# A change to a kernel

A Trainium2 kernel in Tile for eight cores. Each change is traced through the code before it is run; then its result is given, and at the end why.

## The inputs

From the reference program:

~~~python
kernel_name = 'mk_flamingo_gated_d1_seqx_r4_1cbab5'
~~~

The reference program's inputs, by name, type and shape, before any split over the cores:

~~~text
x: bfloat16 [2, 1024, 256]
ctx_1024: bfloat16 [2, 64, 256]
g_xattn: bfloat16 [1]
g_ffn: bfloat16 [1]
L0_xattn_Wq: bfloat16 [256, 1024]
L0_xattn_Wk: bfloat16 [256, 1024]
L0_xattn_Wv: bfloat16 [256, 1024]
L0_xattn_Wo: bfloat16 [1024, 256]
L0_xattn_bo: bfloat16 [256]
L0_ffn_gate_w: bfloat16 [256, 8]
L0_ffn_w1: bfloat16 [8, 256, 1024]
L0_ffn_b1: bfloat16 [8, 1024]
L0_ffn_w2: bfloat16 [8, 1024, 256]
L0_ffn_b2: bfloat16 [8, 256]
~~~

## The kernel

This version passes the check below.

~~~python
from contextlib import ExitStack
from concourse import mybir
import concourse.bass as bass
from concourse.libnrt import CoreAddress, get_dma_mask_from_physical, logical_to_physical_core_id
from concourse.masks import make_identity
BF = mybir.dt.bfloat16
F32 = mybir.dt.float32
U32 = mybir.dt.uint32
AF = mybir.ActivationFunctionType
ALU = mybir.AluOpType
AX = mybir.AxisListType
WF = 768
def input_shard_spec():
    return {"x": ("core_a", ("core_b", "hbm"), None), "ctx_1024": ("core_a", None, None)}
def nth_engine(mask, n):
    return [1 << i for i in range(16) if mask >> i & 1][n]
def kernel(tc, ins, outs):
    nc = tc.nc
    V, S, P, T = nc.vector, nc.scalar, nc.gpsimd, nc.tensor
    with (
        tc.sbuf_pool(name="sb", bufs=1) as sb,
        tc.psum_pool(name="ps", bufs=8) as ps,
        nc.allow_low_precision(reason="bf16 probabilities and residual"),
        tc.manual_schedule(),
        ExitStack() as stack,
    ):
        n_ps = [0]
        def bank(dt=F32):
            n_ps[0] += 1
            return ps.tile([128, 512 if dt == F32 else 1024], dt, tag="bank", name=f"bank{n_ps[0]}")
        def tile(shape, dt, name):
            return sb.tile(shape, dt, name=name)
        xt = tile([128, 2, 256], BF, "xt")
        ctx = tile([64, 256], BF, "ctx")
        wq = tile([128, 2, 1024], BF, "wq")
        wk = tile([128, 2, 1024], BF, "wk")
        wv = tile([128, 2, 1024], BF, "wv")
        wo = tile([128, 8, 256], BF, "wo")
        qsrc = ins["L0_xattn_Wq"].rearrange("(c p) f -> p c f", p=128)
        nc.sync.dma_start(out=xt[:], in_=ins["x"].rearrange("o (t p) d -> p (o t) d", p=128))
        S.dma_start(out=ctx[:], in_=ins["ctx_1024"].rearrange("o k d -> (o k) d"))
        nc.sync.dma_start(out=wk[:], in_=ins["L0_xattn_Wk"].rearrange("(c p) f -> p c f", p=128))
        nc.sync.dma_start(out=wq[:, :, 0:512], in_=qsrc[:, :, 0:512])
        nc.sync.dma_start(out=wq[:, :, 512:1024], in_=qsrc[:, :, 512:1024])
        gx = tile([128, 2], BF, "gx")
        nc.sync.dma_start(out=gx[:, 0:1], in_=ins["g_xattn"][:].unsqueeze(0).broadcast_to([128, 1]))
        nc.sync.dma_start(out=wv[:], in_=ins["L0_xattn_Wv"].rearrange("(c p) f -> p c f", p=128))
        nc.sync.dma_start(out=wo[:], in_=ins["L0_xattn_Wo"].rearrange("(c p) f -> p c f", p=128))
        nc.sync.dma_start(out=gx[:, 1:2], in_=ins["g_ffn"][:].unsqueeze(0).broadcast_to([128, 1]))
        bo = tile([128, 256], BF, "bo")
        nc.sync.dma_start(out=bo[:], in_=ins["L0_xattn_bo"][:].unsqueeze(0).broadcast_to([128, 256]))
        gate = tile([128, 2, 8], BF, "gate")
        nc.sync.dma_start(out=gate[:], in_=ins["L0_ffn_gate_w"].rearrange("(c p) e -> p c e", p=128))
        b1r = tile([64, 128], BF, "b1r")
        nc.sync.dma_start(out=b1r[:], in_=ins["L0_ffn_b1"].rearrange("e (j p) -> (e j) p", p=128))
        w1p = tile([128, 8, 2, WF], BF, "w1p")
        for e in range(8):
            nc.sync.dma_start(
                out=w1p[:, e], in_=ins["L0_ffn_w1"][e].rearrange("(c p) f -> p c f", p=128)[:, :, 0:WF]
            )
        b2b = tile([128, 8, 256], BF, "b2b")
        nc.sync.dma_start(out=b2b[:], in_=ins["L0_ffn_b2"][:].unsqueeze(0).broadcast_to([128, 8, 256]))
        warm = tile([128, 512], BF, "warm")
        V.memset(warm[:], 0.0)
        ones = tile([1, 128], BF, "ones")
        V.memset(ones[:], 1.0)
        onesf = tile([1, 128], F32, "onesf")
        V.memset(onesf[:], 1.0)
        eps = tile([128, 1], F32, "eps")
        V.memset(eps[:], 1e-5)
        ind2 = tile([128, 2], BF, "ind2")
        V.memset(ind2[:], 0.0)
        V.memset(ind2[0:64, 0:1], 1.0)
        V.memset(ind2[64:128, 1:2], 1.0)
        onesq = tile([128, 128], BF, "onesq")
        V.memset(onesq[:], 1.0 / 256.0)
        mone = tile([128, 2], F32, "mone")
        V.memset(mone[:], -1.0)
        ident = tile([128, 128], BF, "ident")
        make_identity(nc, ident[:])
        pieces = [(0, slice(0, 256)), (1, slice(0, 128)), (1, slice(128, 256))]
        yall = [tile([128, 7, 256], BF, f"yall{t}") for t in range(2)]
        for piece in yall:
            P.memset(piece[:], 0.0)
        lall = tile([1, 4, 8], F32, "lall")
        cc = stack.enter_context(
            tc.collective(
                replica_groups=[list(range(8))], shared_outs=[lall[:, 0:3, :], *(piece[:] for piece in yall)], sems=1 + len(pieces)
            )
        )
        recv = cc.sems
        S.preload_act_table_set("natural_log_exp_and_others")
        def dummies(n):
            w = bank()
            for _ in range(n):
                T.matmul(w[:], lhsT=warm[:, 0:128], rhs=warm[:], start=True, stop=True)
        dummies(5)
        st1 = tile([128, 2, 6], F32, "st1")
        mv1 = tile([128, 2, 2], F32, "mv1")
        ln1 = tile([128, 2], F32, "ln1")
        rs1 = tile([128, 2], F32, "rs1")
        xn = tile([128, 2, 256], BF, "xn")
        xnT = tile([128, 2, 256], BF, "xnT")
        for t in range(2):
            V.bn_stats(out=st1[:, t, :], in_=xt[:, t, :])
            V.bn_aggr(out=mv1[:, t, :], in_=st1[:, t, :])
            S.activation(out=ln1[:, t : t + 1], in_=mv1[:, t, 1:2], func=AF.Ln, bias=eps[:])
            S.activation(out=rs1[:, t : t + 1], in_=ln1[:, t : t + 1], func=AF.Exp, scale=-0.5)
        ctxT = tile([128, 2, 64], BF, "ctxT")
        tp = bank(BF)
        for c in range(2):
            T.transpose(tp[:, c * 64 : (c + 1) * 64], ctx[:, c * 128 : (c + 1) * 128], ident[0:64, 0:64])
        S.copy(ctxT[:].rearrange("p c k -> p (c k)"), tp[:, 0:128])
        dummies(2)
        for t in range(2):
            V.tensor_scalar(
                xn[:, t, :], xt[:, t, :], mv1[:, t, 0:1], rs1[:, t : t + 1], op0=ALU.subtract, op1=ALU.mult
            )
        for t in range(2):
            tp = bank(BF)
            for c in range(2):
                T.transpose(tp[:, c * 128 : (c + 1) * 128], xn[:, t, c * 128 : (c + 1) * 128], ident[:])
            V.tensor_copy(xnT[:, :, t * 128 : (t + 1) * 128], tp[:, 0:256].rearrange("p (c k) -> p c k", c=2))
        def ctx_proj(w):
            b = bank()
            for j in range(8):
                for c in range(2):
                    T.matmul(
                        b[:, j * 64 : (j + 1) * 64],
                        lhsT=w[:, c, j * 128 : (j + 1) * 128],
                        rhs=ctxT[:, c, :],
                        start=(c == 0),
                        stop=(c == 1),
                    )
            return b[:].rearrange("p (j k) -> p j k", j=8)
        kb = ctx_proj(wk)
        kT = tile([128, 8, 64], BF, "kT")
        S.mul(kT[:, 0:4, :], kb[:, 0:4, :], 0.125)
        V.tensor_scalar(kT[:, 4:8, :], kb[:, 4:8, :], 0.125, None, op0=ALU.mult)
        vT = tile([128, 8, 64], BF, "vT")
        qT = tile([128, 8, 256], BF, "qT")
        def q_proj(g, copy):
            b = bank()
            for jj in range(2):
                j = 2 * g + jj
                for c in range(2):
                    T.matmul(
                        b[:, jj * 256 : (jj + 1) * 256],
                        lhsT=wq[:, c, j * 128 : (j + 1) * 128],
                        rhs=xnT[:, c, :],
                        start=(c == 0),
                        stop=(c == 1),
                    )
            copy(qT[:, 2 * g : 2 * g + 2, :].rearrange("p j k -> p (j k)"), b[:])
        def tok(t):
            return slice(t * 128, (t + 1) * 128)
        def half(h):
            return slice(h * 64, (h + 1) * 64)
        nmx = tile([128, 2, 2, 2, 4], BF, "nmx")
        rcx = tile([128, 2, 2, 2, 2, 2], BF, "rcx")
        et = tile([128, 2, 2, 2, 256], BF, "et")
        pT = tile([128, 2, 2, 2, 256], BF, "pT")
        vwo = tile([128, 2, 2, 2, 256], BF, "vwo")
        sT = {}
        def per_key(column):
            return column.broadcast_to([128, 64])
        def row_max(u):
            b = [bank(), bank()]
            for t in range(2):
                for jj in range(4):
                    for par in range(2):
                        T.matmul(
                            b[par][:, (t * 4 + jj) * 64 : (t * 4 + jj + 1) * 64],
                            lhsT=qT[half(par), 4 * u + jj, tok(t)],
                            rhs=kT[half(par), 4 * u + jj, :],
                            start=True,
                            stop=True,
                        )
            for par in range(2):
                V.tensor_reduce(
                    out=nmx[:, par, u].rearrange("p t j -> p (t j)"),
                    in_=b[par][:].rearrange("p (h k) -> p h k", h=8),
                    axis=AX.X,
                    op=ALU.max,
                    negate=True,
                )
        def scores_T(u):
            b = sT[u] = [bank(), bank()]
            for i in range(2):
                for s in range(2):
                    j = 4 * u + 2 * s + i
                    for par in range(2):
                        T.matmul(
                            b[s][half(par ^ s), i * 256 : (i + 1) * 256],
                            lhsT=kT[half(par), j, :],
                            rhs=qT[half(par), j, :],
                            start=(i == 0),
                            stop=False,
                            skip_group_check=True,
                        )
        def exps(u):
            b = sT[u]
            for s in range(2):
                for i in range(2):
                    for t in range(2):
                        for pos in range(2):
                            T.matmul(
                                b[s][half(pos), i * 256 + t * 128 : i * 256 + t * 128 + 128],
                                lhsT=per_key(nmx[:, pos ^ s, u, t, 2 * s + i : 2 * s + i + 1]),
                                rhs=ident[:],
                                start=False,
                                stop=True,
                                skip_group_check=True,
                            )
            for s in range(2):
                S.activation(out=et[:, u, s].rearrange("p i k -> p (i k)"), in_=b[s][:], func=AF.Exp)
        def sums(u):
            b = bank()
            for s in range(2):
                for t in range(2):
                    for i in range(2):
                        n = (s * 2 + t) * 2 + i
                        T.matmul(
                            b[:, 2 * n : 2 * n + 2], lhsT=et[:, u, s, i, tok(t)], rhs=ind2[:], start=True, stop=True
                        )
            V.reciprocal(rcx[:, u].rearrange("p s t i h -> p (s t i h)"), b[:, 0:16])
        def probs(u):
            b = [bank(BF), bank(BF)]
            for s in range(2):
                for i in range(2):
                    for t in range(2):
                        for pos in range(2):
                            T.transpose(
                                b[s][half(pos), i * 256 + t * 128 : i * 256 + t * 128 + 128],
                                per_key(rcx[:, u, s, t, i, pos : pos + 1]),
                                ident[:],
                            )
            for s in range(2):
                V.tensor_tensor(
                    pT[:, u, s].rearrange("p i k -> p (i k)"),
                    et[:, u, s].rearrange("p i k -> p (i k)"),
                    b[s][:, 0:512],
                    op=ALU.mult,
                )
        def vwo_half(u, copies):
            b = [bank(), bank()]
            for i in range(2):
                for s in range(2):
                    j = 4 * u + 2 * s + i
                    for par in range(2):
                        T.matmul(
                            b[s][half(par ^ s), i * 256 : (i + 1) * 256],
                            lhsT=vT[half(par), j, :],
                            rhs=wo[half(par), j, :],
                            start=True,
                            stop=True,
                        )
            for s in range(2):
                copies[s](vwo[:, u, s].rearrange("p i k -> p (i k)"), b[s][:])
        g2 = tile([128, 2], F32, "g2")
        tg = tile([128, 2], F32, "tg")
        xb = tile([128, 2, 256], BF, "xb")
        tgbo = tile([128, 256], BF, "tgbo")
        def tanh_gate(i):
            c = slice(i, i + 1)
            P.tensor_scalar(g2[:, c], gx[:, c], 2.0, 80.0, op0=ALU.mult, op1=ALU.min)
            S.activation(out=g2[:, c], in_=g2[:, c], func=AF.Exp)
            P.tensor_scalar(g2[:, c], g2[:, c], 1.0, None, op0=ALU.add)
            P.tensor_tensor(tg[:, c], g2[:, c], mone[:, c], op=ALU.pow)
            P.tensor_scalar(tg[:, c], tg[:, c], -2.0, 1.0, op0=ALU.mult, op1=ALU.add)
        q_proj(0, S.copy)
        q_proj(1, V.tensor_copy)
        row_max(0)
        scores_T(0)
        q_proj(2, S.copy)
        q_proj(3, S.copy)
        row_max(1)
        scores_T(1)
        tanh_gate(0)
        exps(0)
        vb = ctx_proj(wv)
        S.copy(vT[:, 0:4, :], vb[:, 0:4, :])
        V.tensor_copy(vT[:, 4:8, :], vb[:, 4:8, :])
        P.tensor_scalar(tgbo[:], bo[:], tg[:, 0:1], None, op0=ALU.mult)
        for t in range(2):
            P.tensor_tensor(xb[:, t, :], tgbo[:], xt[:, t, :], op=ALU.add)
        exps(1)
        sums(0)
        vwo_half(0, (S.copy, S.copy))
        probs(0)
        obank = [bank(), bank()]
        def attn_out(t, u):
            for s in range(2):
                for i in range(2):
                    n = (u * 2 + s) * 2 + i
                    T.matmul(
                        obank[t][:, 0:256],
                        lhsT=pT[:, u, s, i, tok(t)],
                        rhs=vwo[:, u, s, i, :],
                        start=(n == 0),
                        stop=(n == 7),
                    )
        sums(1)
        vwo_half(1, (S.copy, S.copy))
        probs(1)
        attn_out(0, 0)
        attn_out(1, 0)
        tanh_gate(1)
        attn_out(0, 1)
        gb = bank()
        for c in range(2):
            T.matmul(gb[:, 0:8], lhsT=onesq[:], rhs=gate[:, c, :], start=(c == 0), stop=(c == 1))
        gatec = tile([128, 2, 8], BF, "gatec")
        V.tensor_tensor(gatec[:], gate[:], gb[:, 0:8].unsqueeze(1).broadcast_to([128, 2, 8]), op=ALU.subtract)
        attn_out(1, 1)
        x2 = tile([128, 2, 256], BF, "x2")
        st2 = tile([128, 2, 6], F32, "st2")
        mv2 = tile([128, 2, 2], F32, "mv2")
        ln2 = tile([128, 2], F32, "ln2")
        rs2 = tile([128, 2], F32, "rs2")
        def fillers(a, b):
            w = bank()
            for e in range(a, b):
                T.matmul(w[:], lhsT=w1p[:, e, 0, 0:128], rhs=warm[:], start=True, stop=True)
        x2n = tile([128, 2, 256], BF, "x2n")
        x2nT = tile([128, 2, 256], BF, "x2nT")
        x2T = tile([128, 2, 256], BF, "x2T")
        z = tile([128, 2, 8], F32, "z")
        def transposed(src, t, dst, copy):
            tp = bank(BF)
            for c in range(2):
                T.transpose(tp[:, c * 128 : (c + 1) * 128], src[:, t, c * 128 : (c + 1) * 128], ident[:])
            copy(dst[:, :, tok(t)], tp[:, 0:256].rearrange("p (c k) -> p c k", c=2))
        def ln2_apply(t):
            V.tensor_scalar(
                x2n[:, t, :], x2[:, t, :], mv2[:, t, 0:1], rs2[:, t : t + 1], op0=ALU.subtract, op1=ALU.mult
            )
        zb = [None, None]
        def residual(t):
            V.scalar_tensor_tensor(x2[:, t, :], obank[t][:, 0:256], tg[:, 0:1], xb[:, t, :], op0=ALU.mult, op1=ALU.add)
        def stats(t):
            V.bn_stats(out=st2[:, t, :], in_=x2[:, t, :])
        def rstd(t):
            V.bn_aggr(out=mv2[:, t, :], in_=st2[:, t, :])
            S.activation(out=ln2[:, t : t + 1], in_=mv2[:, t, 1:2], func=AF.Ln, bias=eps[:])
            S.activation(out=rs2[:, t : t + 1], in_=ln2[:, t : t + 1], func=AF.Exp, scale=-0.5)
        def logits(t):
            zb[t] = bank()
            for c in range(2):
                T.matmul(zb[t][:, 0:8], lhsT=x2T[:, c, tok(t)], rhs=gatec[:, c, :], start=(c == 0), stop=(c == 1))
        def z_out(t):
            V.tensor_scalar(z[:, t, :], zb[t][:, 0:8], 1.0 / 1024.0, None, op0=ALU.mult)
        residual(0)
        stats(0)
        transposed(x2, 0, x2T, S.copy)
        residual(1)
        rstd(0)
        stats(1)
        logits(0)
        transposed(x2, 1, x2T, S.copy)
        fillers(0, 2)
        rstd(1)
        logits(1)
        fillers(2, 3)
        z_out(0)
        z_out(1)
        S.preload_act_table(AF.Gelu)
        lg = bank()
        for t in range(2):
            T.matmul(lg[0:1, 0:8], lhsT=rs2[:, t : t + 1], rhs=z[:, t, :], start=(t == 0), stop=(t == 1))
        ln2_apply(0)
        V.tensor_copy(lall[:, 3, :], lg[0:1, 0:8])
        tp1 = bank(BF)
        T.transpose(tp1[:, 0:64], b1r[:], ident[0:64, 0:64])
        b1T = tile([128, 64], F32, "b1T")
        S.copy(b1T[:], tp1[:, 0:64])
        for arm in tc.SwitchCoreId([mybir.EngineType.Pool], n=128):
            rank = arm.logical % 8
            sends = []
            for slot in range(3):
                peer = rank // 4 * 4 + (rank - 1 - slot) % 4
                phys = logical_to_physical_core_id(arm.logical - rank + peer, arm.node_id_4)
                mask = get_dma_mask_from_physical(arm.pa.phys, phys)
                sends.append(
                    bass.RemoteDMATransfer(
                        dma_engine_mask=nth_engine(mask, slot),
                        srcs=[lall[:, 3, :]],
                        dsts=[
                            bass.Dst(
                                lall[:, slot, :],
                                rid=arm.pa.rid,
                                pnc=CoreAddress.from_physical(phys).pnc,
                                write_sem=recv[0].sem,
                            )
                        ],
                        alu_op=bass.HOSTGEN_ALU_COPY,
                    )
                )
            cc.remote_dma_fused(sends)
        cc.wait_inc(recv[0], 3, acquire=[lall[:, 0:3, :]])
        ln2_apply(1)
        transposed(x2n, 0, x2nT, S.copy)
        transposed(x2n, 1, x2nT, S.copy)
        fillers(3, 8)
        logit = tile([1, 8], F32, "logit")
        V.tensor_reduce(out=logit[:], in_=lall[:].rearrange("p r e -> p e r"), axis=AX.X, op=ALU.add)
        top = tile([1, 8], F32, "top")
        V.max(top[:], logit[:])
        idx = tile([1, 8], U32, "idx")
        V.max_index(idx[:], top[:], logit[:])
        def load_idx(eng, k):
            return nc.values_load(
                idx[0:1, k : k + 1],
                engines=(eng.engine,),
                min_val=0,
                max_val=7,
                skip_runtime_bounds_check_because="max_index over 8 values returns 0..7",
            )
        w1r = tile([128, 2, 2, 1024 - WF], BF, "w1r")
        w2s = tile([128, 2, 8, 256], BF, "w2s")
        es = []
        def load_w2(k):
            nc.sync.dma_start(
                out=w2s[:, k], in_=ins["L0_ffn_w2"][bass.ds(es[k], 1)].rearrange("o (c p) f -> p (o c) f", p=128)
            )
        def load_w1(k):
            nc.sync.dma_start(
                out=w1r[:, k],
                in_=ins["L0_ffn_w1"][bass.ds(es[k], 1)].rearrange("o (c p) f -> p (o c) f", p=128)[:, :, WF:1024],
            )
        es.append(load_idx(nc.sync, 0))
        load_w2(0)
        load_w1(0)
        es.append(load_idx(nc.sync, 1))
        load_w1(1)
        load_w2(1)
        b1s = tile([128, 2, 8], F32, "b1s")
        ev = []
        for k in range(2):
            ev.append(load_idx(V, k))
            V.tensor_copy(b1s[:, k, :], b1T[:, bass.ds(ev[k] * 8, 8)])
        d = tile([1, 1], F32, "d")
        V.tensor_sub(d[:], top[:, 0:1], top[:, 1:2])
        th = tile([1, 1], F32, "th")
        S.activation(out=th[:], in_=d[:], func=AF.Tanh, scale=0.5)
        cw1 = tile([1, 2], F32, "cw1")
        V.tensor_scalar(cw1[:, 0:1], th[:], 0.5, 0.5, op0=ALU.mult, op1=ALU.add)
        V.tensor_scalar(cw1[:, 1:2], th[:], -0.5, 0.5, op0=ALU.mult, op1=ALU.add)
        hT = tile([128, 2, 8, 256], BF, "hT")
        ep = []
        cw = tile([128, 2], F32, "cw")
        x2b = tile([128, 2, 256], F32, "x2b")
        def ffn1(k, g):
            b = bank()
            for jj in range(2):
                j = 2 * g + jj
                for c in range(2):
                    if j * 128 < WF:
                        w = w1p[:, bass.ds(ep[k], 1), c, j * 128 : (j + 1) * 128].rearrange("p o f -> p (o f)")
                    else:
                        w = w1r[:, k, c, j * 128 - WF : (j + 1) * 128 - WF]
                    T.matmul(b[:, jj * 256 : (jj + 1) * 256], lhsT=w, rhs=x2nT[:, c, :], start=(c == 0), stop=(c == 1))
            if g != 1:
                for jj in range(2):
                    j = 2 * g + jj
                    S.activation(
                        out=hT[:, k, j, :], in_=b[:, jj * 256 : (jj + 1) * 256], func=AF.Gelu, bias=b1s[:, k, j : j + 1]
                    )
            else:
                pre = tile([128, 2, 256], F32, f"pre{k}{g}")
                V.tensor_tensor(
                    pre[:],
                    b[:].rearrange("p (j k) -> p j k", j=2),
                    b1s[:, k, 2 * g : 2 * g + 2].unsqueeze(2).broadcast_to([128, 2, 256]),
                    op=ALU.add,
                )
                S.activation(out=hT[:, k, 2 * g : 2 * g + 2, :], in_=pre[:], func=AF.Gelu)
        for k in range(2):
            ep.append(load_idx(T, k))
            for g in range(3):
                ffn1(k, g)
        cb = bank()
        T.matmul(cb[:, 0:2], lhsT=onesf[:], rhs=cw1[:], start=True, stop=True)
        V.tensor_scalar(cw[:], cb[:, 0:2], tg[:, 1:2], None, op0=ALU.mult)
        def add_b2(t):
            for k in range(2):
                V.scalar_tensor_tensor(
                    x2b[:, t, :],
                    b2b[:, bass.ds(ev[k], 1), :].rearrange("p o f -> p (o f)"),
                    cw[:, k : k + 1],
                    x2[:, t, :] if k == 0 else x2b[:, t, :],
                    op0=ALU.mult,
                    op1=ALU.add,
                )
        acc = tile([128, 2, 256], F32, "acc")
        y = [tile([128, cols.stop - cols.start], BF, f"y{i}") for i, (_, cols) in enumerate(pieces)]
        fb = {(i, k): bank() for i in range(3) for k in range(2)}
        done = dict.fromkeys(fb, 0)
        def ffn2(i, k, js):
            t, cols = pieces[i]
            b = fb[i, k][:, 0 : cols.stop - cols.start]
            for j in js:
                n = done[i, k]
                T.matmul(b, lhsT=hT[:, k, j, tok(t)], rhs=w2s[:, k, j, cols], start=(n == 0), stop=(n == 7))
                done[i, k] = n + 1
            if done[i, k] == 8:
                V.scalar_tensor_tensor(
                    acc[:, t, cols] if k == 0 else y[i][:],
                    b,
                    cw[:, k : k + 1],
                    x2b[:, t, cols] if k == 0 else acc[:, t, cols],
                    op0=ALU.mult,
                    op1=ALU.add,
                )
        ffn2(0, 0, range(6))
        add_b2(0)
        add_b2(1)
        for k in range(2):
            ffn1(k, 3)
        ffn2(1, 0, range(6))
        ffn2(2, 0, range(6))
        ffn2(0, 0, (6, 7))
        ffn2(0, 1, range(8))
        for i in (1, 2):
            ffn2(i, 0, (6, 7))
            ffn2(i, 1, range(8))
        total = {}
        for arm in tc.SwitchCoreId([mybir.EngineType.Pool], n=128):
            rank = arm.logical % 8
            root = logical_to_physical_core_id(arm.logical - rank, arm.node_id_4)
            if rank:
                to = CoreAddress.from_physical(root)
                for i in range(3):
                    cc.remote_dma(
                        yall[pieces[i][0]][:, rank - 1, pieces[i][1]],
                        y[i][:],
                        remote_sem=recv[1 + i],
                        pid=to.pnc,
                        routing_id=arm.pa.rid,
                        dma_engine_mask=get_dma_mask_from_physical(arm.pa.phys, root),
                    )
            else:
                peers = [logical_to_physical_core_id(arm.logical + r, arm.node_id_4) for r in range(1, 8)]
                n_inc = sum(get_dma_mask_from_physical(p, arm.pa.phys).bit_count() for p in peers)
                for i in range(3):
                    cc.wait_inc(recv[1 + i], n_inc, acquire=[yall[pieces[i][0]][:]])
        odst = outs[0].rearrange("b (r t p) d -> p (b r) t d", p=128, t=2)
        for i, (t, cols) in enumerate(pieces):
            S.dma_start(out=odst[:, 0, t, cols], in_=y[i][:])
        for t in range(2):
            nc.sync.dma_start(out=odst[:, 1:8, t, :], in_=yall[t][:])
~~~

## The check

Each version is built for the chip and then run in the instruction-level simulator with its race detector on. The run must end, and the outputs must be finite and agree with the reference within bounds. A version can fail by a data race, a semaphore race, a deadlock, NaN or inf, wrong values, a read of memory that it has not written, or a refusal by the build. The simulator fills memory that was never written with NaN and refuses most reads of bytes that still belong to an earlier tile. Tile gives a tile its slot at its first write; tiles of one tag take their slots in the order in which the code first writes them, while other ready work may be reordered; a deadlock over slots is found when the kernel is built.

## Change 1, to the kernel above

~~~diff
--- before.py
+++ after.py
@@ -9,7 +9,7 @@
 AF = mybir.ActivationFunctionType
 ALU = mybir.AluOpType
 AX = mybir.AxisListType
-WF = 768
+WF = 640
 def input_shard_spec():
     return {"x": ("core_a", ("core_b", "hbm"), None), "ctx_1024": ("core_a", None, None)}
 def nth_engine(mask, n):
@@ -58,8 +58,8 @@
             nc.sync.dma_start(
                 out=w1p[:, e], in_=ins["L0_ffn_w1"][e].rearrange("(c p) f -> p c f", p=128)[:, :, 0:WF]
             )
-        b2b = tile([128, 8, 256], BF, "b2b")
-        nc.sync.dma_start(out=b2b[:], in_=ins["L0_ffn_b2"][:].unsqueeze(0).broadcast_to([128, 8, 256]))
+        b2r = tile([1, 2048], BF, "b2r")
+        nc.sync.dma_start(out=b2r[:], in_=ins["L0_ffn_b2"].rearrange("e d -> (e d)").unsqueeze(0))
         warm = tile([128, 512], BF, "warm")
         V.memset(warm[:], 0.0)
         ones = tile([1, 128], BF, "ones")
@@ -135,8 +135,9 @@
             return b[:].rearrange("p (j k) -> p j k", j=8)
         kb = ctx_proj(wk)
         kT = tile([128, 8, 64], BF, "kT")
-        S.mul(kT[:, 0:4, :], kb[:, 0:4, :], 0.125)
-        V.tensor_scalar(kT[:, 4:8, :], kb[:, 4:8, :], 0.125, None, op0=ALU.mult)
+        k_lo = S.mul(kT[:, 0:4, :], kb[:, 0:4, :], 0.125)
+        k_hi = V.tensor_scalar(kT[:, 4:8, :], kb[:, 4:8, :], 0.125, None, op0=ALU.mult)
+        tc.declare_no_dep(k_hi.ins, k_lo.ins, reason="disjoint columns")
         vT = tile([128, 8, 64], BF, "vT")
         qT = tile([128, 8, 256], BF, "qT")
         def q_proj(g, copy):
@@ -268,27 +269,30 @@
             P.tensor_scalar(g2[:, c], g2[:, c], 1.0, None, op0=ALU.add)
             P.tensor_tensor(tg[:, c], g2[:, c], mone[:, c], op=ALU.pow)
             P.tensor_scalar(tg[:, c], tg[:, c], -2.0, 1.0, op0=ALU.mult, op1=ALU.add)
+        tanh_gate(0)
+        P.tensor_scalar(tgbo[:], bo[:], tg[:, 0:1], None, op0=ALU.mult)
+        for t in range(2):
+            P.tensor_tensor(xb[:, t, :], tgbo[:], xt[:, t, :], op=ALU.add)
         q_proj(0, S.copy)
         q_proj(1, V.tensor_copy)
+        q_proj(2, S.copy)
+        q_proj(3, S.copy)
         row_max(0)
         scores_T(0)
-        q_proj(2, S.copy)
-        q_proj(3, S.copy)
         row_max(1)
         scores_T(1)
-        tanh_gate(0)
+        vb = ctx_proj(wv)
+        S.copy(vT[:].rearrange("p j k -> p (j k)"), vb.rearrange("p j k -> p (j k)"))
         exps(0)
-        vb = ctx_proj(wv)
-        S.copy(vT[:, 0:4, :], vb[:, 0:4, :])
-        V.tensor_copy(vT[:, 4:8, :], vb[:, 4:8, :])
-        P.tensor_scalar(tgbo[:], bo[:], tg[:, 0:1], None, op0=ALU.mult)
-        for t in range(2):
-            P.tensor_tensor(xb[:, t, :], tgbo[:], xt[:, t, :], op=ALU.add)
         exps(1)
+        def vwo_copy(dst, src):
+            S.mul(dst, src, tg[:, 0:1])
+        vwo_half(0, (vwo_copy, vwo_copy))
         sums(0)
-        vwo_half(0, (S.copy, S.copy))
         probs(0)
         obank = [bank(), bank()]
+        for t in range(2):
+            T.matmul(obank[t][:, 0:256], lhsT=ident[:], rhs=xb[:, t, :], start=True, stop=False)
         def attn_out(t, u):
             for s in range(2):
                 for i in range(2):
@@ -297,11 +301,11 @@
                         obank[t][:, 0:256],
                         lhsT=pT[:, u, s, i, tok(t)],
                         rhs=vwo[:, u, s, i, :],
-                        start=(n == 0),
+                        start=False,
                         stop=(n == 7),
                     )
         sums(1)
-        vwo_half(1, (S.copy, S.copy))
+        vwo_half(1, (vwo_copy, vwo_copy))
         probs(1)
         attn_out(0, 0)
         attn_out(1, 0)
@@ -318,8 +322,10 @@
         mv2 = tile([128, 2, 2], F32, "mv2")
         ln2 = tile([128, 2], F32, "ln2")
         rs2 = tile([128, 2], F32, "rs2")
+        fill = []
         def fillers(a, b):
             w = bank()
+            fill[:] = [w]
             for e in range(a, b):
                 T.matmul(w[:], lhsT=w1p[:, e, 0, 0:128], rhs=warm[:], start=True, stop=True)
         x2n = tile([128, 2, 256], BF, "x2n")
@@ -335,35 +341,25 @@
             V.tensor_scalar(
                 x2n[:, t, :], x2[:, t, :], mv2[:, t, 0:1], rs2[:, t : t + 1], op0=ALU.subtract, op1=ALU.mult
             )
-        zb = [None, None]
-        def residual(t):
-            V.scalar_tensor_tensor(x2[:, t, :], obank[t][:, 0:256], tg[:, 0:1], xb[:, t, :], op0=ALU.mult, op1=ALU.add)
-        def stats(t):
-            V.bn_stats(out=st2[:, t, :], in_=x2[:, t, :])
-        def rstd(t):
+        zb = bank()
+        def logits(t):
+            for c in range(2):
+                T.matmul(
+                    zb[:, t * 8 : t * 8 + 8], lhsT=x2T[:, c, tok(t)], rhs=gatec[:, c, :], start=(c == 0), stop=(c == 1)
+                )
+        for t in range(2):
+            S.copy(x2[:, t, :], obank[t][:, 0:256])
+            V.bn_stats(out=st2[:, t, :], in_=obank[t][:, 0:256])
+        transposed(x2, 0, x2T, S.copy)
+        for t in range(2):
             V.bn_aggr(out=mv2[:, t, :], in_=st2[:, t, :])
-            S.activation(out=ln2[:, t : t + 1], in_=mv2[:, t, 1:2], func=AF.Ln, bias=eps[:])
-            S.activation(out=rs2[:, t : t + 1], in_=ln2[:, t : t + 1], func=AF.Exp, scale=-0.5)
-        def logits(t):
-            zb[t] = bank()
-            for c in range(2):
-                T.matmul(zb[t][:, 0:8], lhsT=x2T[:, c, tok(t)], rhs=gatec[:, c, :], start=(c == 0), stop=(c == 1))
-        def z_out(t):
-            V.tensor_scalar(z[:, t, :], zb[t][:, 0:8], 1.0 / 1024.0, None, op0=ALU.mult)
-        residual(0)
-        stats(0)
-        transposed(x2, 0, x2T, S.copy)
-        residual(1)
-        rstd(0)
-        stats(1)
+        S.activation(out=ln2[:], in_=mv2[:, :, 1], func=AF.Ln, bias=eps[:])
+        S.activation(out=rs2[:], in_=ln2[:], func=AF.Exp, scale=-0.5)
+        transposed(x2, 1, x2T, V.tensor_copy)
         logits(0)
-        transposed(x2, 1, x2T, S.copy)
-        fillers(0, 2)
-        rstd(1)
         logits(1)
-        fillers(2, 3)
-        z_out(0)
-        z_out(1)
+        fillers(0, 3)
+        V.tensor_scalar(z[:].rearrange("p t e -> p (t e)"), zb[:, 0:16], 1.0 / 1024.0, None, op0=ALU.mult)
         S.preload_act_table(AF.Gelu)
         lg = bank()
         for t in range(2):
@@ -402,6 +398,7 @@
         transposed(x2n, 0, x2nT, S.copy)
         transposed(x2n, 1, x2nT, S.copy)
         fillers(3, 8)
+        T.matmul(fill[0][:], lhsT=ones[:], rhs=b2r[:, 0:512], start=True, stop=True)
         logit = tile([1, 8], F32, "logit")
         V.tensor_reduce(out=logit[:], in_=lall[:].rearrange("p r e -> p e r"), axis=AX.X, op=ALU.add)
         top = tile([1, 8], F32, "top")
@@ -429,10 +426,10 @@
                 in_=ins["L0_ffn_w1"][bass.ds(es[k], 1)].rearrange("o (c p) f -> p (o c) f", p=128)[:, :, WF:1024],
             )
         es.append(load_idx(nc.sync, 0))
-        load_w2(0)
         load_w1(0)
         es.append(load_idx(nc.sync, 1))
         load_w1(1)
+        load_w2(0)
         load_w2(1)
         b1s = tile([128, 2, 8], F32, "b1s")
         ev = []
@@ -449,74 +446,71 @@
         hT = tile([128, 2, 8, 256], BF, "hT")
         ep = []
         cw = tile([128, 2], F32, "cw")
-        x2b = tile([128, 2, 256], F32, "x2b")
-        def ffn1(k, g):
+        def ffn1(k, js):
             b = bank()
-            for jj in range(2):
-                j = 2 * g + jj
+            for jj, j in enumerate(js):
                 for c in range(2):
                     if j * 128 < WF:
                         w = w1p[:, bass.ds(ep[k], 1), c, j * 128 : (j + 1) * 128].rearrange("p o f -> p (o f)")
                     else:
                         w = w1r[:, k, c, j * 128 - WF : (j + 1) * 128 - WF]
                     T.matmul(b[:, jj * 256 : (jj + 1) * 256], lhsT=w, rhs=x2nT[:, c, :], start=(c == 0), stop=(c == 1))
-            if g != 1:
-                for jj in range(2):
-                    j = 2 * g + jj
+            if js != (2, 3):
+                for jj, j in enumerate(js):
                     S.activation(
                         out=hT[:, k, j, :], in_=b[:, jj * 256 : (jj + 1) * 256], func=AF.Gelu, bias=b1s[:, k, j : j + 1]
                     )
             else:
-                pre = tile([128, 2, 256], F32, f"pre{k}{g}")
+                pre = tile([128, 2, 256], F32, f"pre{k}")
                 V.tensor_tensor(
                     pre[:],
                     b[:].rearrange("p (j k) -> p j k", j=2),
-                    b1s[:, k, 2 * g : 2 * g + 2].unsqueeze(2).broadcast_to([128, 2, 256]),
+                    b1s[:, k, 2:4].unsqueeze(2).broadcast_to([128, 2, 256]),
                     op=ALU.add,
                 )
-                S.activation(out=hT[:, k, 2 * g : 2 * g + 2, :], in_=pre[:], func=AF.Gelu)
+                S.activation(out=hT[:, k, 2:4, :], in_=pre[:], func=AF.Gelu)
         for k in range(2):
             ep.append(load_idx(T, k))
-            for g in range(3):
-                ffn1(k, g)
+            for js in ((0, 1), (2, 3), (4,)):
+                ffn1(k, js)
         cb = bank()
         T.matmul(cb[:, 0:2], lhsT=onesf[:], rhs=cw1[:], start=True, stop=True)
         V.tensor_scalar(cw[:], cb[:, 0:2], tg[:, 1:2], None, op0=ALU.mult)
-        def add_b2(t):
-            for k in range(2):
-                V.scalar_tensor_tensor(
-                    x2b[:, t, :],
-                    b2b[:, bass.ds(ev[k], 1), :].rearrange("p o f -> p (o f)"),
-                    cw[:, k : k + 1],
-                    x2[:, t, :] if k == 0 else x2b[:, t, :],
-                    op0=ALU.mult,
-                    op1=ALU.add,
-                )
         acc = tile([128, 2, 256], F32, "acc")
         y = [tile([128, cols.stop - cols.start], BF, f"y{i}") for i, (_, cols) in enumerate(pieces)]
         fb = {(i, k): bank() for i in range(3) for k in range(2)}
         done = dict.fromkeys(fb, 0)
+        for i, (t, cols) in enumerate(pieces):
+            for k in range(2):
+                n = cols.stop - cols.start
+                T.matmul(
+                    fb[i, k][:, 0:n],
+                    lhsT=ones[:],
+                    rhs=b2r[:, bass.ds(ep[k] * 256 + cols.start, n)],
+                    start=True,
+                    stop=False,
+                )
         def ffn2(i, k, js):
             t, cols = pieces[i]
             b = fb[i, k][:, 0 : cols.stop - cols.start]
             for j in js:
                 n = done[i, k]
-                T.matmul(b, lhsT=hT[:, k, j, tok(t)], rhs=w2s[:, k, j, cols], start=(n == 0), stop=(n == 7))
+                T.matmul(b, lhsT=hT[:, k, j, tok(t)], rhs=w2s[:, k, j, cols], start=False, stop=(n == 7))
                 done[i, k] = n + 1
             if done[i, k] == 8:
                 V.scalar_tensor_tensor(
                     acc[:, t, cols] if k == 0 else y[i][:],
                     b,
                     cw[:, k : k + 1],
-                    x2b[:, t, cols] if k == 0 else acc[:, t, cols],
+                    x2[:, t, cols] if k == 0 else acc[:, t, cols],
                     op0=ALU.mult,
                     op1=ALU.add,
                 )
+        for k in range(2):
+            ffn1(k, (5,))
         ffn2(0, 0, range(6))
-        add_b2(0)
-        add_b2(1)
         for k in range(2):
-            ffn1(k, 3)
+            ffn1(k, (6, 7))
         ffn2(1, 0, range(6))
         ffn2(2, 0, range(6))
         ffn2(0, 0, (6, 7))
~~~

### Trace

1. The hunks, in order.
- `WF` goes from 768 to 640, so `w1p` is [128, 8, 2, 640] and `w1r` is [128, 2, 2, 384].
- `b2b` becomes `b2r` [1, 2048].
- The two `kT` writers get names and a `tc.declare_no_dep`.
- `tanh_gate(0)`, `tgbo` and `xb` move up. `q_proj(2)` and `q_proj(3)` move before `row_max(0)`. `vb` moves before `exps(0)` and gets one copy.
- `vwo_copy` scales by `tg`. `obank` is seeded by an identity matmul of `xb`, and `attn_out` uses `start=False`.
- `fill` remembers the filler bank, and a matmul of `ones` with `b2r` goes into it.
- The residual, statistics and logits are rewritten, with one `zb` bank.
- `load_w2(0)` moves after `load_w1(1)`.
- `ffn1` takes column tuples. `x2b` and `add_b2` go, and six bias matmuls open the `fb` banks.

2. Does WF = 640 keep each column block in a loaded buffer? For j = 0 the slice of `w1p` is 0:128. For j = 4, 512 < 640, so it is 512:640, the last block. For j = 5 the test 640 < 640 is false and `w1r` gives 0:128; j = 7 gives 256:384. The DMA takes `[:, :, WF:1024]`, 384 columns. All eight j are covered by `(0, 1), (2, 3), (4,), (5,), (6, 7)`, and j = 5 to 7 run after `load_w1`.

3. Space: `w1p` falls from 24576 to 20480 bytes per partition, `w1r` grows from 2048 to 3072, `b2r` takes the 4096 of `b2b`, and `x2b` (2048) is gone. The total shrinks.

4. The `b2r` operands. The DMA writes 2048 BF elements on partition 0. `ones` [1, 128] is memset to 1.0 under that name. The matmul has K = 1, M = 128, and N = 512 in the filler or N = 256 or 128 in `fb`. The index `ep[k] * 256 + cols.start` reaches at most 7·256 + 128 + 128 = 2048, inside the tile. `ep[k]` is loaded for the tensor engine, which is the engine that uses it. No unwritten byte is read.

5. Does opening six `fb` banks early exhaust eight slots? Before them come five-column `ffn1` work (six tiles) and `cb`. Each is released by a ScalarE or VectorE reader that takes `b1s` or `tg` beside its bank, and none of them waits on `fb`. Then six `fb` tiles are live and two slots remain. `ffn1(0, (5,))` and `ffn1(1, (5,))` take those two. `ffn1(0, (6, 7))` waits for a Gelu that depends on `w1r` and `b1s` only. There is no cycle.

6. Attention slots. When `vb` is first written, `sT[0]` and `sT[1]` hold four banks; the `row_max` and `q_proj` banks are freed by reductions and copies that do not depend on `vb`. Later `obank` holds two, `sums(1)` one, `vwo_half(1)` two and `probs(1)` two: seven. This fits.

7. Values in `obank`. The seed is `ident` times `xb`, with `xb = tg·bo + x`, and `start=True` over columns 0:256. Later matmuls add P·(tg·V·Wo), since `vwo_copy` multiplies by `tg[:, 0:1]`, the same for every partition. The old form was `tg·sum + xb`, so the sums agree. The seed goes through the PE, so the accumulate bits are set on those columns; no second group uses the bank.

8. `zb`: `logits(0)` writes columns 0:8 and finishes, then `logits(1)` starts on 8:16 in the same bank. The Trainium skill's PSUM page says that the first matmul of a group clears bits and not data. Group 0 has already received both of its matmuls, so its data stays. `z` reads 16 columns in (t, e) order, matching `z` [128, 2, 8].

9. Statistics: `mv2[:, :, 1]` is [128, 2] and matches `ln2` and `rs2`. Both `bn_aggr` precede it. `bn_stats` reads the PSUM bank that ScalarE also reads in `S.copy(x2[:, t, :], obank[t][:, 0:256])`. No dependency is waived there, so Tile's same-bank tracking orders the two engines.

10. FFN output: the bias matmul has `start=True`, then eight matmuls follow with `start=False`, and the last stops at n = 7. The bank holds h·w2 + b2, times `cw[k]`, plus `x2` and then `acc`. That equals the old `x2b` form. Pieces 1 and 2 use separate banks.

11. The moved gate: `g2`, `tg`, `mone`, `gx` and `bo` are all written by earlier DMA or memset lines, and `xt` is loaded. Closed by those lines. `S.mul(dst, src, tg[:, 0:1])` corresponds to an activation with a [128, 1] scale, which ScalarE takes.

12. The waived dependency. `k_lo = S.mul(kT[:, 0:4, :], kb[:, 0:4, :], 0.125)` reads `kb` columns 0:256 fp32, bytes 0 to 1023 of one 2 KiB bank. `k_hi = V.tensor_scalar(kT[:, 4:8, :], kb[:, 4:8, :], ...)` reads bytes 1024 to 2047 of that bank, on all 128 partitions. Tile would serialize the pair because they are two engines on one bank. `tc.declare_no_dep(k_hi.ins, k_lo.ins, reason="disjoint columns")` drops that edge.

13. Does anything else order them? Both wait for the matmuls of `ctx_proj(wk)`. ScalarE's previous instruction is the `ctxT` copy, and VectorE's is the `xnT` copy; neither links `k_lo` to `k_hi`. The first joint reader of `kT` comes after both. So after the last matmul both become ready and may read the bank together.

14. Are disjoint columns enough? The `kT` writes are disjoint in SBUF. In PSUM they are not enough: the Trainium skill's PSUM page measures a collision for ScalarE read with VectorE read in one bank and quadrant, disjoint columns included, and bad read data with it. Both reads span all four quadrants of the same bank, so the stated reason does not close it.

15. Weighing: steps 2 to 11 close on slot counts, index ranges and algebra. Step 12 leaves an unordered two-engine access to one PSUM bank, early in the kernel and on every schedule. The remaining doubt is whether the check counts two reads as a bank conflict. The forecast is a PSUM bank conflict on `kb`.

Verdict before the run: it fails with a data race (chance of passing: 33 in 100).

### Result

The version failed with a data race.

~~~text
concourse.bass_interp.WorkerRaceCondition: Worker process crashed during simulation: 1 (exit code 1), 2 (exit code 1), 3 (exit code 1), 4 (exit code 1), 5 (exit code 1), 6 (exit code 1), 7 (exit code 1), 8 (exit code 1)
Worker 1 raised bass_rust.PsumBankConflict: PSUM bank conflict (core 0): DVE READ(bank6_203) and the earlier Activation READ(bank6_203) both use PSUM bank 3, partitions 0-31, and nothing orders them: the earlier instruction is Activation instruction #7 and engine DVE is only synchronized with Activation instructions through #6. Two engines may not access one 2048-byte PSUM bank within the same 32-partition quadrant at the same time, reads included and whether or not their bytes overlap (here partitions 0-127 on Activation and 0-127 on DVE): the bank is one single-ported RAM per partition and t [cut]
Prior Instruction I-221 : ACT Activation wait:S[PE_88]>=29 out=[dt.bfloat16@kT_220_set:[[512, 128], [1, 256]]] in=[dt.float32@bank6_203_set:[[512, 128], [1, 256]], 0, 0.125, 0] func=ActivationFunctionType.Identity  update:S[Activation_88]++1 layer=timed_kernel
Current Instruction I-222 : DVE TensorScalarPtr wait:S[PE_88]>=29 out=[dt.bfloat16@kT_220_set+256:[[512, 128], [1, 256]]] in=[dt.float32@bank6_203_set+256:[[512, 128], [1, 256]], 0.125] op0=AluOpType.mult reverse0=False op1=AluOpType.bypass reverse1=False apply_transpose=False is_tensor_scalar_addr=False is_scalar_tensor_tensor=False is_tensor_tensor_scan=False negate_second_output=False  update:S[DVE_88]++1 layer=timed_kernel
Prior Instruction Traceback:
File "kernel.py", line 138, in kernel
k_lo = S.mul(kT[:, 0:4, :], kb[:, 0:4, :], 0.125)
~~~

## Trying a fix

Step 12 found it: the waived pair is Prior Instruction I-221 (`k_lo`, columns 0:256) and Current Instruction I-222 (`k_hi`, from column 256), both reading bank6_203 in PSUM bank 3. Each waits only for S[PE_88]>=29. Removing the waiver restores their order; no other line waives one.

~~~diff
--- before.py
+++ after.py
@@ -138,5 +138,4 @@
         k_lo = S.mul(kT[:, 0:4, :], kb[:, 0:4, :], 0.125)
         k_hi = V.tensor_scalar(kT[:, 4:8, :], kb[:, 4:8, :], 0.125, None, op0=ALU.mult)
-        tc.declare_no_dep(k_hi.ins, k_lo.ins, reason="disjoint columns")
         vT = tile([128, 8, 64], BF, "vT")
         qT = tile([128, 8, 256], BF, "qT")
~~~

Without the waiver, Tile makes `k_hi` wait for `k_lo`, since two engines read one bank. The wait points backward in program order, so it closes no cycle and adds no tile. The remaining risk is a later fault the stop hid: the early `fb` banks with `ffn1`, the register-held `b2r` slice, or rounding. Six `fb` tiles plus two fit eight slots, and the index ends at 2048, so a pass is likely. Chance of passing: 87 in 100.

The patched version passed the check.

The run confirms that removing the waiver is enough for the check; it was not run on a chip. The patch cures the fault: Tile again orders the two readers of `kb`. It gives up the one line of the change meant to let them overlap, and the names `k_lo` and `k_hi` remain without a use. The run tested the other hunks only together, so it proves none of them alone. The code shows no other waiver to mend.

## Why change 1 failed

The rule that decides the case stands in the Trainium skill's PSUM page: two engines may not use one bank and quadrant at once, two reads included and whichever bytes they touch. Before the change Tile's same-bank tracking stood between these two reads.

A chip could raise this fault too: the PSUM page measured such a pair of reads raising `PSUM_COLLISION`, with wrong data for colliding readers.

On a chip. This kernel: not run.

The trace in hindsight. The forecast was right. Steps 12 to 14 decided it: the waived edge, the search for another ordering, and the bank rule that ignores columns.

Step 11 is false where it says that `g2`, `tg` and others "are all written by earlier DMA or memset lines". `g2` is written first by `P.tensor_scalar(g2[:, c], gx[:, c], ...)`, and `tg` by `P.tensor_tensor(tg[:, c], g2[:, c], mone[:, c], op=ALU.pow)`, both inside `tanh_gate`. The moved call still precedes their readers, so its conclusion stands.

Step 5 is false where it says that the Gelu that frees a slot for `ffn1(0, (6, 7))` depends on `w1r` and `b1s` only: the matmuls before it also read `x2nT`. That tile is written before the `fb` banks are opened and does not depend on them, so there is still no cycle.

The failing run settles the doubt left in step 15: the check does count two reads as a bank conflict. The patched version then passed with the early `fb` banks of step 5 and the bias indices of step 4 in place.

To carry over. When a change waives a dependency between two of TensorE, ScalarE and VectorE on PSUM, compare banks and 32-partition quadrants rather than columns. Where both match and nothing else orders the two accesses, it is a conflict, even when both are reads.
